# Start-up order of the weight hi/lo split for the first weight group on the scalar and vector engines

A Trainium2 kernel in raw Bass, reviewed for correctness before it was run.

## The reference

~~~python
import numpy as np
import jax
import jax.numpy as jnp
def _softmax(x, axis=-1):
    return jax.nn.softmax(x, axis=axis)
def _gelu(x):
    return jax.nn.gelu(x, approximate=True)
def _silu(x):
    return jax.nn.silu(x)
def _sigmoid(x):
    return jax.nn.sigmoid(x)
def _layernorm(x, axis=-1, eps=1e-05):
    m = jnp.mean(x, axis=axis, keepdims=True)
    v = jnp.var(x, axis=axis, keepdims=True)
    return (x - m) / jnp.sqrt(v + eps)
def _scatter_add(tgt, idx, src, axis=0):
    return tgt.at[idx].add(src)
def _segment_sum(src, seg, n):
    return jax.ops.segment_sum(src, seg, n)
kernel_name = 'mk_rec_standalone_d1_rec_r8_619559'
def setup_inputs(seed: int=0):
    np.random.seed(seed)
    _w = jnp.asarray
    def _rec_inputs():
        import jax
        import jax.numpy as jnp
        _rk = jax.random.key(seed)
        r_x = -0.00154741 + 1.00114 * jax.random.normal(jax.random.fold_in(_rk, 1), (512, 64), jnp.float32)
        return r_x
    r_x = _rec_inputs()
    def _L0_rec_setup():
        import jax, jax.numpy as jnp
        import numpy as np
        import itertools
        LN_EPS = 1e-05
        def _combo_idx(d):
            pairs = np.array(list(itertools.combinations(range(d), 2)), dtype=np.int32)
            trips = np.array(list(itertools.combinations(range(d), 3)), dtype=np.int32)
            return (pairs, trips)
        key = jax.random.key(seed)
        k1, k2 = jax.random.split(key)
        d, batch, out_dim = (64, 512, 512)
        total = d + d * (d - 1) // 2 + d * (d - 1) * (d - 2) // 6
        x = jax.random.normal(k1, (batch, d), dtype=jnp.float32)
        W = jax.random.normal(k2, (total, out_dim), dtype=jnp.float32) * (1.0 / np.sqrt(total))
        b = jnp.zeros((out_dim,), dtype=jnp.float32)
        gamma = jnp.ones((out_dim,), dtype=jnp.float32)
        beta = jnp.zeros((out_dim,), dtype=jnp.float32)
        return {'x': x, 'W': W, 'b': b, 'gamma': gamma, 'beta': beta}
    _L0_rec_all = _L0_rec_setup()
    _L0_rec_in = {k: v for k, v in _L0_rec_all.items() if k in ('W', 'b', 'gamma', 'beta')}
    del _L0_rec_all
    return {'r_x': r_x, 'L0_rec_W': _L0_rec_in['W'], 'L0_rec_b': _L0_rec_in['b'], 'L0_rec_gamma': _L0_rec_in['gamma'], 'L0_rec_beta': _L0_rec_in['beta']}
def reference(r_x, L0_rec_W, L0_rec_b, L0_rec_gamma, L0_rec_beta):
    import jax
    import jax.numpy as jnp
    def _L0_rec_ref(x, W, b, gamma, beta):
        import jax, jax.numpy as jnp
        import numpy as np
        import itertools
        LN_EPS = 1e-05
        def _combo_idx(d):
            pairs = np.array(list(itertools.combinations(range(d), 2)), dtype=np.int32)
            trips = np.array(list(itertools.combinations(range(d), 3)), dtype=np.int32)
            return (pairs, trips)
        d = x.shape[1]
        pairs, trips = _combo_idx(d)
        pw = x[:, pairs[:, 0]] * x[:, pairs[:, 1]]
        tp = x[:, trips[:, 0]] * x[:, trips[:, 1]] * x[:, trips[:, 2]]
        feats = jnp.concatenate([x, pw, tp], axis=1)
        h = feats @ W + b
        mu = jnp.mean(h, axis=-1, keepdims=True)
        var = jnp.var(h, axis=-1, keepdims=True)
        hn = (h - mu) * jax.lax.rsqrt(var + LN_EPS) * gamma + beta
        return jax.nn.relu(hn)
    y = _L0_rec_ref(r_x, L0_rec_W, L0_rec_b, L0_rec_gamma, L0_rec_beta)
    return y
_drawn_inputs = setup_inputs
def setup_inputs(seed=0):
    import zlib
    import numpy as np
    out = dict(_drawn_inputs(seed))
    spreads = {'L0_rec_b': (0.0, 0.1), 'L0_rec_gamma': (1.0, 0.2), 'L0_rec_beta': (0.0, 0.1)}
    factors = {}
    for name, (base, spread) in spreads.items():
        noise = np.random.default_rng([zlib.crc32(name.encode()), seed]).standard_normal(out[name].shape)
        drawn = base * np.exp(spread * noise) if base else spread * noise
        out[name] = jnp.asarray(drawn.astype(out[name].dtype))
    for name, factor in factors.items():
        out[name] = (out[name] * factor).astype(out[name].dtype)
    return out
~~~

## The kernel before

This version passed the check below.

~~~python
from contextlib import ExitStack
import concourse.bass as bass
from concourse import mybir
F32 = mybir.dt.float32
F32R = mybir.dt.float32r
ALU = mybir.AluOpType
ACT = mybir.ActivationFunctionType
EPS = 1e-5
D, BATCH, OUT = 64, 512, 512
P = 128
BT = BATCH // P
PAIRS = D * (D - 1) // 2
TRIPLES = D * (D - 1) * (D - 2) // 6
TOTAL = D + PAIRS + TRIPLES
PT = -(-PAIRS // P)
LEAD = PT * P - PAIRS
def n_pairs(i):
    return (D - 1 - i) * (D - 2 - i) // 2
def first_pair(i):
    return PAIRS - (D - i) * (D - 1 - i) // 2
def first_triple(i):
    return TOTAL - (D - i) * (D - 1 - i) * (D - 2 - i) // 6
MIN_TILES = 2
GROUPS = sum(n_pairs(i) >= MIN_TILES * P for i in range(D))
SEGMENTS = []
_tiles = 0
for _n in range(MIN_TILES, PT):
    _gs = [g for g in range(GROUPS) if n_pairs(GROUPS - 1 - g) // P == _n]
    SEGMENTS.append((_n, _gs[0], len(_gs), _tiles))
    _tiles += _n * len(_gs)
PAIR_TILE0 = _tiles
PACK_TILE0 = PAIR_TILE0 + PT
RUNS = [(0, D - LEAD, 0, None, None)]
_row = D - LEAD
for _i in range(D - 2):
    _rows = n_pairs(_i) % P if _i < GROUPS else n_pairs(_i)
    if _rows:
        RUNS.append((_row, _rows, first_triple(_i), _i, LEAD + first_pair(_i + 1)))
        _row += _rows
PACKED = _row
PACKS = -(-PACKED // P)
LAST_ROWS = PACKED - (PACKS - 1) * P
def pieces(tile):
    out = []
    for at, rows, w, x, p in RUNS:
        lo, hi = max(at, tile * P), min(at + rows, (tile + 1) * P)
        if lo < hi:
            out.append((lo - tile * P, hi - lo, w + lo - at, x, None if p is None else p + lo - at))
    return out
def pair_runs(tile):
    out = []
    for j in range(D - 1):
        at = LEAD + first_pair(j)
        lo, hi = max(at, tile * P), min(at + D - 1 - j, (tile + 1) * P)
        if lo < hi:
            out.append((lo - tile * P, hi - lo, j, j + 1 + lo - at))
    return out
RING = 8
GATHER = 4
FSLOTS = 8
SELECTED = MIN_TILES
PACK_BATCH = PT
BATCHES = -(-PACKS // PACK_BATCH)
LAST = 5
def feature_at(tile):
    return tile + RING if tile < FSLOTS else PT + tile
def selections():
    import numpy as np
    sel = np.zeros((D, SELECTED * 2 * P), np.float32)
    for f in range(SELECTED):
        for p0, rows, j, k in pair_runs(PT - 1 - f):
            for r in range(rows):
                sel[j, f * 2 * P + p0 + r] = 1.0
                sel[k + r, f * 2 * P + P + p0 + r] = 1.0
    return sel
def build(nc, x, x_t, sel, w, b, gamma, beta, out):
    ctx = ExitStack()
    with ctx:
        def sb(name, shape, dt=F32):
            return ctx.enter_context(nc.sbuf_tensor(name, shape, dt))
        def sem(name):
            return ctx.enter_context(nc.semaphore(name))
        p_hi = sb("p_hi", [P, PT, BATCH], F32R)
        p_lo = sb("p_lo", [P, PT, BATCH], F32R)
        w_raw = sb("w_raw", [P, 2, PT, OUT])
        w_hi = sb("w_hi", [P, RING, OUT], F32R)
        w_lo = sb("w_lo", [P, RING, OUT], F32R)
        left = sb("left", [P, GATHER, BATCH])
        right = sb("right", [P, GATHER, BATCH])
        prod = sb("prod", [P, GATHER, BATCH])
        acc = sb("acc", [P, BT, OUT])
        x_col = sb("x_col", [P, BT, D])
        b_all = sb("b_all", [P, OUT])
        gamma_all = sb("gamma_all", [P, OUT])
        beta_all = sb("beta_all", [P, OUT])
        stats = sb("stats", [P, BT, 6])
        mean_var = sb("mean_var", [P, BT, 2])
        small = sb("small", [P, BT, 6])
        psum = ctx.enter_context(nc.psum_tensor("psum", [P, 2 * BT, OUT], F32))
        p_list = nc.dram_tensor("p_list", (PT * P, BATCH), F32, kind="Internal").ap()
        consts_in = sem("consts_in")
        start_in = [sem("start_in_x"), sem("start_in_sel")]
        selected = sem("selected")
        factor_copied = sem("factor_copied")
        gathered = [sem(f"gathered{s}") for s in range(GATHER)]
        packed_gathered = [sem(f"packed_gathered{s}") for s in range(GATHER)]
        norm_in = sem("norm_in")
        ones_set = sem("ones_set")
        prod_ready = sem("prod_ready")
        p_stored = sem("p_stored")
        feat_hi = sem("feat_hi")
        p_ready = sem("p_ready")
        f_ready = sem("f_ready")
        w_landed = sem("w_landed")
        pack_landed = [sem(f"pack_landed{s}") for s in range(BATCHES)]
        hi_ready = sem("hi_ready")
        lo_ready = sem("lo_ready")
        w_used = sem("w_used")
        drained = sem("drained")
        all_summed = [sem(f"all_summed{m}") for m in range(BT)]
        ln_step = sem("ln_step")
        veps_ready = sem("veps_ready")
        root_ready = sem("root_ready")
        normed = sem("normed")
        relu_done = sem("relu_done")
        stored = sem("stored")
        block = ctx.enter_context(nc.Block())
        def gather_dmas(f):
            s = f % GATHER
            first, second = [], []
            if f < PT:
                tile = PT - 1 - f
                if tile == 0:
                    first.append((left[0:LEAD, s, :], x_t[D - LEAD:D, :]))
                for p0, rows, j, k in pair_runs(tile):
                    first.append((left[p0:p0 + rows, s, :], x_t[j:j + 1, :].to_broadcast([rows, BATCH])))
                    second.append((right[p0:p0 + rows, s, :], x_t[k:k + rows, :]))
                return first, second
            for p0, rows, _, i, q in pieces(f - PT):
                if i is None:
                    first.append((left[p0:p0 + rows, s, :], x_t[0:rows, :]))
                else:
                    first.append((left[p0:p0 + rows, s, :], x_t[i:i + 1, :].to_broadcast([rows, BATCH])))
                    second.append((right[p0:p0 + rows, s, :], p_list[q:q + rows, :]))
            return first, second
        GATHER_DONE = [None] * SELECTED
        for f in range(SELECTED, PT + PACKS):
            signal = (gathered if f < PT else packed_gathered)[f % GATHER]
            earlier = max([v for s, v in GATHER_DONE[SELECTED:] if s is signal], default=0)
            GATHER_DONE.append((signal, earlier + 16 * sum(map(len, gather_dmas(f)))))
        ONES = {PT - 1: 1, PT: 2}
        def row_of_full(g, n):
            a = g + (D - GROUPS)
            return TOTAL - a * (a - 1) * (a - 2) // 6 - n * P
        def result(m):
            return (right, prod)[m // 2][:, m % 2, :]
        @block.sync
        def _(sp):
            def load(row, n, buf):
                src = w[bass.ds(row, n * P), :].rearrange("(t p) o -> p t o", p=P)
                sp.dma_start(w_raw[:, buf, 0:n, :], src).then_inc(w_landed, 16)
            sp.dma_start(left[0:D, SELECTED, :], x_t).then_inc(start_in[0], 16)
            before = []
            for n, g0, count, k0 in SEGMENTS:
                before += [k0 + n * c for c in range(count)]
            for n, g0, count, k0 in SEGMENTS:
                peel = 2 if g0 == 0 else 1
                for g in range(g0, g0 + peel):
                    if g >= 1:
                        sp.wait_ge(w_landed, 16 * g)
                    if g >= 2:
                        sp.wait_ge(lo_ready, before[g - 1])
                    load(row_of_full(g, n), n, g % 2)
                if count > peel:
                    with sp.Fori(g0 + peel, g0 + count) as g:
                        sp.wait_ge(w_landed, g * 16)
                        sp.wait_ge(lo_ready, (g - (g0 + 1)) * n + k0)
                        load(row_of_full(g, n), n, g % 2)
            sp.wait_ge(w_landed, 16 * GROUPS)
            sp.wait_ge(lo_ready, before[GROUPS - 1])
            sp.dma_start(w_raw[:, GROUPS % 2, :, :], w[D - LEAD:D - LEAD + PT * P, :].rearrange("(t p) o -> p t o", p=P)).then_inc(w_landed, 16)
            sp.wait_ge(p_stored, 16 * PT)
            for f in range(PT, PT + PACKS):
                sp.wait_ge(prod_ready, f - GATHER + 1)
                for dst, src in gather_dmas(f)[1]:
                    sp.dma_start(dst, src).then_inc(GATHER_DONE[f][0], 16)
            for m in range(BT):
                sp.wait_ge(relu_done, m + 1)
                sp.dma_start(out[m * P:(m + 1) * P, :], result(m)).then_inc(stored, 16)
            sp.wait_ge(stored, 16 * BT)
        @block.gpsimd
        def _(pool):
            def ones(f, value):
                nc.gpsimd.memset(right[0:(LEAD if f < PT else D - LEAD), f % GATHER, :], 1.0).then_inc(ones_set, 1)
            def gather(f):
                if f == SELECTED:
                    pool.wait_ge(selected, SELECTED)
                if f >= GATHER:
                    pool.wait_ge(prod_ready, f - GATHER + 1)
                if f in ONES:
                    ones(f, 1.0)
                for dst, src in sum(gather_dmas(f), []) if f < PT else []:
                    pool.dma_start(dst, src).then_inc(GATHER_DONE[f][0], 16)
            def store(f):
                tile = PT - 1 - f
                pool.wait_ge(prod_ready, f + 1)
                if f:
                    pool.wait_ge(p_stored, 16 * f)
                pool.dma_start(p_list[tile * P:(tile + 1) * P, :], prod[:, f % GATHER, :]).then_inc(p_stored, 16)
            for f in range(SELECTED, PT):
                gather(f)
                store(f - 2)
            pool.dma_start(gamma_all[:], gamma.to_broadcast([P, OUT])).then_inc(norm_in, 16)
            pool.dma_start(beta_all[:], beta.to_broadcast([P, OUT])).then_inc(norm_in, 16)
            for f in range(PT - 2, PT):
                store(f)
            gather(PT)
            for batch in range(BATCHES):
                pool.wait_ge(lo_ready, PAIR_TILE0 + PT * batch)
                for tile in range(PACK_BATCH * batch, min(PACKS, PACK_BATCH * (batch + 1))):
                    for p0, rows, row, _, _ in pieces(tile):
                        pool.dma_start(w_raw[p0:p0 + rows, (GROUPS + 1 + batch) % 2, tile % PACK_BATCH, :],
                                     w[row:row + rows, :]).then_inc(pack_landed[batch], 16)
        @block.scalar
        def _(act):
            def split_hi(raw, k, rows=P):
                act.wait_ge(w_used, k + 1)
                nc.scalar.copy(w_hi[0:rows, k % RING, :], raw).then_inc(hi_ready, 1)
            act.dma_start(right[0:D, SELECTED, 0:SELECTED * 2 * P], sel).then_inc(start_in[1], 16)
            act.dma_start(x_col[:], x.rearrange("(m p) d -> p m d", p=P)).then_inc(consts_in, 16)
            act.dma_start(b_all[:], b.to_broadcast([P, OUT])).then_inc(consts_in, 16)
            for f in range(SELECTED):
                act.wait_ge(selected, f + 1)
                nc.scalar.copy(right[:, f, :], psum[:, BT + 2 * f + 1, :]).then_inc(factor_copied, 1)
            for n, g0, count, k0 in SEGMENTS:
                with act.Fori(g0, g0 + count) as g:
                    act.wait_ge(w_landed, g * 16 + 16)
                    for t in range(n):
                        split_hi(w_raw[:, g % 2, n - 1 - t, :], (g - g0) * n + (k0 + t))
            act.wait_ge(w_landed, 16 * (GROUPS + 1))
            def gather_left(f):
                act.wait_ge(prod_ready, f - GATHER + 1)
                for dst, src in gather_dmas(f)[0]:
                    act.dma_start(dst, src).then_inc(GATHER_DONE[f][0], 16)
            def gather_lefts(at):
                for j in range(PACKS):
                    if at == (0 if j < GATHER else feature_at(j - GATHER) + 1):
                        gather_left(PT + j)
            for t in range(PT):
                split_hi(w_raw[:, GROUPS % 2, t, :], PAIR_TILE0 + t)
                gather_lefts(t)
            for batch in range(BATCHES):
                tiles = range(PACK_BATCH * batch, min(PACKS, PACK_BATCH * (batch + 1)))
                act.wait_ge(pack_landed[batch], 16 * sum(len(pieces(t)) for t in tiles))
                for tile in tiles:
                    rows = P if tile < PACKS - 1 else LAST_ROWS
                    split_hi(w_raw[0:rows, (GROUPS + 1 + batch) % 2, tile % PACK_BATCH, :], PACK_TILE0 + tile, rows)
                    gather_lefts(PT + tile)
            for m in range(BT):
                act.wait_ge(veps_ready, m + 1)
                nc.scalar.activation(small[:, m, 1:2], small[:, m, 0:1], ACT.Sqrt).then_inc(root_ready, 1)
                act.wait_ge(normed, m + 1)
                o = result(m)
                nc.scalar.activation(o, o, ACT.Relu).then_inc(relu_done, 1)
        @block.vector
        def _(dve):
            dve.sem_inc(drained, 2 * BT)
            steps = [0]
            def after(ins):
                steps[0] += 1
                ins.then_inc(ln_step, 1)
                dve.wait_ge(ln_step, steps[0])
            def split_lo(raw, k, rows=P):
                dve.wait_ge(hi_ready, k + 1)
                nc.vector.tensor_tensor(w_lo[0:rows, k % RING, :], raw, w_hi[0:rows, k % RING, :].bitcast(F32),
                                        ALU.subtract).then_inc(lo_ready, 1)
            def multiply(f, rows=P):
                s = f % GATHER
                if f >= SELECTED:
                    dve.wait_ge(*GATHER_DONE[f])
                else:
                    dve.wait_ge(factor_copied, f + 1)
                if f in ONES:
                    dve.wait_ge(ones_set, ONES[f])
                if GATHER <= f < PT + GATHER:
                    dve.wait_ge(p_stored, 16 * (f - GATHER + 1))
                if f >= GATHER:
                    dve.wait_ge(prod_ready, f - GATHER + 1)
                nc.vector.tensor_tensor(prod[0:rows, s, :], left[0:rows, s, :] if f >= SELECTED else psum[:, BT + 2 * f, :], right[0:rows, s, :], ALU.mult).then_inc(prod_ready, 1)
                dve.wait_ge(prod_ready, f + 1)
            def split(f, hi, lo, ready, rows=P):
                s = f % GATHER
                nc.vector.tensor_copy(hi, prod[0:rows, s, :]).then_inc(feat_hi, 1)
                dve.wait_ge(feat_hi, f + 1)
                nc.vector.tensor_tensor(lo, prod[0:rows, s, :], hi.bitcast(F32), ALU.subtract).then_inc(ready, 1)
            def build_p(f):
                tile = PT - 1 - f
                multiply(f)
                split(f, p_hi[:, tile, :], p_lo[:, tile, :], p_ready)
            def drain(g, tiles, first=False):
                dve.wait_ge(w_used, tiles + RING)
                for m in range(BT):
                    if not first:
                        dve.wait_ge(drained, g * BT + (BT + m + 1))
                    nc.vector.scalar_tensor_tensor(
                        out=acc[:, m, :], in0=psum[:, (g % 2) * BT + m, :], scalar=x_col[:, m, bass.ds((GROUPS - 1) - g, 1)],
                        in1=b_all[:] if first else acc[:, m, :], op0=ALU.mult, op1=ALU.add).then_inc(drained, 1)
            def lo_of_group(g, n, g0, k0):
                for t in range(n):
                    split_lo(w_raw[:, g % 2, n - 1 - t, :], (g - g0) * n + (k0 + t))
            for f in range(SELECTED):
                build_p(f)
            for n, g0, count, k0 in SEGMENTS:
                peel = 2 if g0 == 0 else 0
                if peel:
                    lo_of_group(0, n, g0, k0)
                    lo_of_group(1, n, g0, k0)
                    dve.wait_ge(consts_in, 32)
                    drain(0, n, first=True)
                with dve.Fori(g0 + peel, g0 + count) as g:
                    lo_of_group(g, n, g0, k0)
                    drain(g - 1, (g - g0) * n + k0)
                build_p(n)
            def packed_lo(tile):
                rows = P if tile < PACKS - 1 else LAST_ROWS
                split_lo(w_raw[0:rows, (GROUPS + 1 + tile // PACK_BATCH) % 2, tile % PACK_BATCH, :], PACK_TILE0 + tile, rows)
            def packed_feature(tile):
                rows = P if tile < PACKS - 1 else LAST_ROWS
                f, s = PT + tile, tile % FSLOTS
                multiply(f, rows)
                dve.wait_ge(w_used, RING + (PAIR_TILE0 if tile < FSLOTS else PACK_TILE0 - FSLOTS) + tile + 1)
                split(f, p_hi[0:rows, s, :], p_lo[0:rows, s, :], f_ready, rows)
            for t in range(PT):
                split_lo(w_raw[:, GROUPS % 2, t, :], PAIR_TILE0 + t)
                if t == 0:
                    drain(GROUPS - 1, PAIR_TILE0)
                for tile in range(FSLOTS):
                    if feature_at(tile) == t:
                        packed_feature(tile)
            for tile in range(PACKS):
                packed_lo(tile)
                if tile >= FSLOTS:
                    packed_feature(tile)
            dve.wait_ge(norm_in, 32)
            dve.wait_ge(prod_ready, PT + PACKS)
            for m in range(BT):
                dve.wait_ge(all_summed[m], 1)
                h = acc[:, m, :]
                o = result(m)
                veps, root, y, yy, c, rstd = (small[:, m, c:c + 1] for c in range(6))
                dve.wait_ge(drained, (GROUPS + 1) * BT + m + 1)
                after(nc.vector.tensor_tensor(h, psum[:, (GROUPS % 2) * BT + m, :], h, ALU.add))
                after(nc.vector.bn_stats(stats[:, m, :], h))
                after(nc.vector.bn_aggr(mean_var[:, m, :], stats[:, m, :]))
                nc.vector.tensor_scalar(veps, mean_var[:, m, 1:2], EPS, None, ALU.add).then_inc(veps_ready, 1)
                after(nc.vector.scalar_tensor_tensor(out=o, in0=h, scalar=mean_var[:, m, 0:1], in1=gamma_all[:], op0=ALU.subtract, op1=ALU.mult))
                dve.wait_ge(root_ready, m + 1)
                after(nc.vector.reciprocal(y, root))
                after(nc.vector.scalar_tensor_tensor(out=yy, in0=y, scalar=veps, in1=y, op0=ALU.mult, op1=ALU.mult))
                after(nc.vector.tensor_scalar(c, yy, -0.5, 1.5, ALU.mult, ALU.add))
                after(nc.vector.tensor_tensor(rstd, y, c, ALU.mult))
                nc.vector.scalar_tensor_tensor(out=o, in0=o, scalar=rstd, in1=beta_all[:], op0=ALU.mult, op1=ALU.add).then_inc(normed, 1)
        @block.tensor
        def _(pe):
            assert FSLOTS % RING == 0
            pe.sem_inc(w_used, RING)
            pe.wait_ge(start_in[0], 16)
            pe.wait_ge(start_in[1], 16)
            for c in range(2 * SELECTED):
                last = nc.tensor.matmul(psum[:, BT + c, :], right[0:D, SELECTED, c * P:(c + 1) * P], left[0:D, SELECTED, :],
                                        start=True, stop=True)
                if c % 2:
                    last.then_inc(selected, 1)
            def k_tile(hi, lo, k, bank, start, stop, rows=P, batch_tiles=range(BT)):
                wh = w_hi[0:rows, k % RING, :]
                wl = w_lo[0:rows, k % RING, :]
                for m in batch_tiles:
                    cols = slice(m * P, (m + 1) * P)
                    nc.tensor.matmul(psum[:, bank + m, :], hi[:, cols], wh, start=start, stop=False)
                    nc.tensor.matmul(psum[:, bank + m, :], hi[:, cols], wl, start=False, stop=False)
                    last = nc.tensor.matmul(psum[:, bank + m, :], lo[:, cols], wh, start=False, stop=stop)
                return last
            for n, g0, count, k0 in SEGMENTS:
                with pe.Fori(g0, g0 + count) as g:
                    pe.wait_ge(drained, g * BT + BT)
                    for t in range(n):
                        k = (g - g0) * n + (k0 + t)
                        if n == MIN_TILES or t == n - 1:
                            pe.wait_ge(p_ready, t + 1)
                        pe.wait_ge(lo_ready, k + 1)
                        last = k_tile(p_hi[:, PT - 1 - t, :], p_lo[:, PT - 1 - t, :], k, (g % 2) * BT, t == 0, t == n - 1)
                        last.then_inc(w_used, 1)
            bank = (GROUPS % 2) * BT
            pe.wait_ge(p_ready, PT)
            pe.wait_ge(drained, (GROUPS + 1) * BT)
            for t in range(PT):
                pe.wait_ge(lo_ready, PAIR_TILE0 + t + 1)
                k_tile(p_hi[:, t, :], p_lo[:, t, :], PAIR_TILE0 + t, bank, t == 0, False).then_inc(w_used, 1)
            def packed(tile, at):
                pe.wait_ge(f_ready, tile + 1)
                pe.wait_ge(lo_ready, tile + (PACK_TILE0 + 1))
                k_tile(p_hi[:, at % FSLOTS, :], p_lo[:, at % FSLOTS, :], PACK_TILE0 + at, bank, False, False).then_inc(w_used, 1)
            rounds = (PACKS - LAST) // FSLOTS
            with pe.Fori(0, rounds * FSLOTS, FSLOTS) as tile:
                for at in range(FSLOTS):
                    packed(tile + at, at)
            for tile in range(rounds * FSLOTS, PACKS - LAST):
                packed(tile, tile)
            for m in range(BT):
                for tile in range(PACKS - LAST, PACKS):
                    rows = P if tile < PACKS - 1 else LAST_ROWS
                    if m == 0:
                        pe.wait_ge(f_ready, tile + 1)
                        pe.wait_ge(lo_ready, PACK_TILE0 + tile + 1)
                    last = k_tile(p_hi[0:rows, tile % FSLOTS, :], p_lo[0:rows, tile % FSLOTS, :], PACK_TILE0 + tile, bank,
                                  False, tile == PACKS - 1, rows, [m])
                last.then_inc(all_summed[m], 1)
def kernel(r_x, L0_rec_W, L0_rec_b, L0_rec_gamma, L0_rec_beta):
    import concourse.bacc as bacc
    import numpy as np
    from concourse.bass_utils import run_bass_kernel_spmd
    nc = bacc.Bacc("TRN2", target_bir_lowering=False, num_devices=1)
    r_x = np.asarray(r_x)
    arrays = {
        "x": np.ascontiguousarray(r_x),
        "x_t": np.ascontiguousarray(r_x.T),
        "sel": selections(),
        "w": np.ascontiguousarray(L0_rec_W),
        "b": np.ascontiguousarray(L0_rec_b).reshape(1, -1),
        "gamma": np.ascontiguousarray(L0_rec_gamma).reshape(1, -1),
        "beta": np.ascontiguousarray(L0_rec_beta).reshape(1, -1),
    }
    args = [nc.dram_tensor(name, a.shape, mybir.dt.from_np(a.dtype), kind="ExternalInput").ap() for name, a in arrays.items()]
    args.append(nc.dram_tensor("out", (BATCH, OUT), F32, kind="ExternalOutput").ap())
    build(nc, *args)
    result = run_bass_kernel_spmd(nc, [arrays], core_ids=[0])
    return result.results[0]["out"]
~~~

## The change

The first weight group needs only its own DMA before it can be split into its float32r high part and its low part. The two pair tiles built by the selection matmuls must wait for two other loads and for the tensor engine. This version splits group 0 before the selected factors are copied on the scalar engine and before the first two pair tiles are built on the vector engine. The scalar loop over the first segment then starts at group 1, and the vector peel keeps only group 1, so every group is still split exactly once.

~~~diff
--- before.py
+++ after.py
@@ -228,16 +228,20 @@
                 nc.scalar.copy(w_hi[0:rows, k % RING, :], raw).then_inc(hi_ready, 1)
             act.dma_start(right[0:D, SELECTED, 0:SELECTED * 2 * P], sel).then_inc(start_in[1], 16)
             act.dma_start(x_col[:], x.rearrange("(m p) d -> p m d", p=P)).then_inc(consts_in, 16)
             act.dma_start(b_all[:], b.to_broadcast([P, OUT])).then_inc(consts_in, 16)
+            def hi_of_group(g, n, g0, k0):
+                act.wait_ge(w_landed, g * 16 + 16)
+                for t in range(n):
+                    split_hi(w_raw[:, g % 2, n - 1 - t, :], (g - g0) * n + (k0 + t))
+            hi_of_group(0, *SEGMENTS[0][:2], 0)
             for f in range(SELECTED):
                 act.wait_ge(selected, f + 1)
                 nc.scalar.copy(right[:, f, :], psum[:, BT + 2 * f + 1, :]).then_inc(factor_copied, 1)
             for n, g0, count, k0 in SEGMENTS:
-                with act.Fori(g0, g0 + count) as g:
-                    act.wait_ge(w_landed, g * 16 + 16)
-                    for t in range(n):
-                        split_hi(w_raw[:, g % 2, n - 1 - t, :], (g - g0) * n + (k0 + t))
+                peel = 1 if g0 == 0 else 0
+                with act.Fori(g0 + peel, g0 + count) as g:
+                    hi_of_group(g, n, g0, k0)
             act.wait_ge(w_landed, 16 * (GROUPS + 1))
             def gather_left(f):
                 act.wait_ge(prod_ready, f - GATHER + 1)
                 for dst, src in gather_dmas(f)[0]:
@@ -307,14 +311,14 @@
                         in1=b_all[:] if first else acc[:, m, :], op0=ALU.mult, op1=ALU.add).then_inc(drained, 1)
             def lo_of_group(g, n, g0, k0):
                 for t in range(n):
                     split_lo(w_raw[:, g % 2, n - 1 - t, :], (g - g0) * n + (k0 + t))
+            lo_of_group(0, *SEGMENTS[0][:2], 0)
             for f in range(SELECTED):
                 build_p(f)
             for n, g0, count, k0 in SEGMENTS:
                 peel = 2 if g0 == 0 else 0
                 if peel:
-                    lo_of_group(0, n, g0, k0)
                     lo_of_group(1, n, g0, k0)
                     dve.wait_ge(consts_in, 32)
                     drain(0, n, first=True)
                 with dve.Fori(g0 + peel, g0 + count) as g:
~~~

## The check

The check is the build for the chip, then a run in the instruction-level simulator with its race detector on. The run must end, and the outputs must be finite and agree with the reference within bounds. The ways it can end:

A. it passes
B. a data race: two accesses to the same memory (SBUF, PSUM or DRAM) that nothing orders, a PSUM bank conflict among them
C. a semaphore race: a wait that different increments can meet, or an increment or clear that is not ordered with a wait and can change what the wait sees
D. deadlock or hang: instructions wait on each other for ever, whether the build finds the cycle, the simulator stops, or the run times out
E. NaN or inf turns up in an output or on the way
F. wrong values: finite, but they differ from the reference by more than the check allows
G. a read of memory that was never written or still holds another tile's data, or an access out of bounds
H. the build refuses the kernel: no space, an operand or instruction that the hardware rules do not allow, or a check of the builder such as low-precision accumulation
I. the chip stops the program with an error

## The review, before the run

**Arguments and trip counts.** `SEGMENTS[0]` is (2, 0, 5, 0), because groups 0 to 4 have 276 to 378 pairs. So `*SEGMENTS[0][:2], 0` binds n=2, g0=0, k0=0, and k takes the values 0 and 1.
- On the scalar engine, `Fori(g0 + peel, g0 + count)` becomes Fori(1, 5) with k from 2 to 9. Later segments keep peel 0.
- On the vector engine, group 0 is split early, group 1 in the peel, and groups 2 to 4 in the loop.
- `hi_ready` and `lo_ready` therefore still rise by one per tile in the order of k. No tile is split twice or left out.
- `split_hi`, `split_lo` and `lo_of_group` are defined before their new calls.

**Deadlock.** The scalar engine now waits first on `w_landed` 16.
- The sync engine issues that load right after the `x_t` load, with no wait in front.
- `w_used` 1 and 2 come from `pe.sem_inc(w_used, RING)`, the first tensor-engine instruction, which itself waits on nothing.
- The vector engine waits for `hi_ready` 1 and 2, which need only those two things. It then goes on to `factor_copied`.
- The selection matmuls wait only on `start_in`. Both of those DMAs are issued ahead of any new wait, so `selected` arrives whatever the splits do. There is no cycle.

**Order formerly implied by `lo_ready`: the place that deserves the least trust.** Before the change, `lo_ready` 1 also meant that both selected pair tiles were built. It no longer does.
- Feature reads: for n == MIN_TILES the tensor engine runs `pe.wait_ge(p_ready, t + 1)` at every tile. Group 0 reads `p_hi[:, 15]` after `p_ready` 1 and `p_hi[:, 14]` after `p_ready` 2. `p_ready` rides on the low-part subtract, which is issued after the wait on `feat_hi`, so both halves are covered.
- PSUM: the selection uses banks 4 to 7. Group 0 writes banks 0 to 3, so it may overlap the scalar read of bank 7 or the vector read of bank 6 without sharing a bank.
- Group 1 writes banks 4 to 7, and its `drained` wait of 8 is met from the start by `dve.sem_inc(drained, 2 * BT)`. The tensor engine has by then passed `p_ready` 2. That means `multiply(1)` has read bank 6, after `factor_copied` 2 covered banks 5 and 7. In addition, `lo_ready` 3 comes only from `lo_of_group(1)`, which follows both `build_p` calls.

**`w_raw` reuse.** Group 2 can now be loaded into buffer 0 sooner, once `w_landed` is 32 and `lo_ready` is 2. `lo_ready` 2 means the vector engine has read both tiles of group 0. The scalar engine read them earlier through `hi_ready` 2. The overwrite is ordered.

**`w_hi` and `w_lo`.** Slots 0 and 1 get their first write here, and nothing read them before. The tensor engine reads them after `lo_ready` k+1, which chains through `hi_ready` to the scalar write. Reuse at k=8 still waits for `w_used` 9.

**`left`, `right` and `prod`.** Selection staging is in slot 2, factor copies are in slots 0 and 1, and the new early work touches none of them. The pool engine still waits on `selected` before it overwrites slot 2.

**Semaphores.** Each of `hi_ready`, `lo_ready`, `w_used` and `drained` has one incrementing engine. Each weight DMA is issued only after the previous one's full `w_landed` count, so a partial count of a later transfer cannot meet the scalar wait. `drain(0)` still asks for `w_used` 10, which two tiles plus RING supply.

**Shapes, dtypes and numerics.** Static index 0 was already used in the vector peel, and static slots were used by the scalar pair tiles. The split is the same arithmetic on the same bytes, and accumulation order on the tensor engine does not change.

Every suspicion closes on an existing wait.

A 94%, B 2%, C 1%, D 1%, E 0.3%, F 0.7%, G 0.5%, H 0.4%, I 0.1%

Forecast: A.

## The result

The version passed the check.

## Which parts matter

Each of these was run through the same check:

- the change without its part at lines 236 to 239 (from `with act.Fori(g0, g0 + count) as g:`) of the kernel before: failed with a data race ("RaceCondition: Single-core race (core 0) / READ(w_raw) without proper synchronization with prior op WRITE(w_raw) that updates w_landed to 48, but this READ only waited on w_landed >= 16. The prior op is SDMA packets on HWDGE queue of SP (qSPDynamicHW) engines 0,1,2,3,4,5,6,7,8,9,10,11,12,13,14,15 (#3 on engine 0). / Prior Instruction I-99 :  SP DMACopy out=[dt.float32@w_raw_set:R[SP_tmp_75][[16384, 128], [512, 2], [1, 512]], R64[SP_bcreg0_lo:SP_bcreg0_hi]] in=[dt.float32@w_set:R[SP_tmp_97][[512, 128], [65536, 2], [1, 512]], R64[SP_bcreg0_lo:SP_bcreg0_hi]")
- the change without its part at lines 311 to 311 (from `for f in range(SELECTED):`) of the kernel before: read memory that it had not written, or went out of bounds ("RuntimeError: Attempt to read data for sbuf tensor w_lo (id: 10) accessed memory that's uninitialized")

## Why

The work moves, but each group is still split once and in the order of k. `SEGMENTS[0]` is (2, 0, 5, 0), so group 0 has the tiles k = 0 and 1. The scalar engine does them in `hi_of_group(0, *SEGMENTS[0][:2], 0)`, and its loop, now `act.Fori(g0 + peel, g0 + count)`, starts at g = 1 with k = 2. The vector engine does them before `build_p`, and its peel keeps only group 1. `hi_ready` and `lo_ready` therefore still count one per tile.

Two runs show that both halves of this accounting carry weight.

**The loop start on the scalar engine.** Without the change to that loop, group 0 is split early and again at g = 0. The first split lets the vector engine raise `lo_ready` to 2, and the sync engine then loads group 2 into buffer 0. Its waits are `w_landed` 32 and `lo_ready` (2 − 1)·2 + 0 = 2.

The second split reads buffer 0 after waiting only for `w_landed` 16. The tool named this pair: a write "that updates w_landed to 48", the third load, against a read that "only waited on w_landed >= 16". By reading, `hi_ready` would also run two ahead, so the vector wait for k = 2 could pass before slot 2 was written. No message shows that part.

**The early call on the vector engine.** With the line in front of `for f in range(SELECTED):` left out and the old call still removed, nothing splits group 0 into `w_lo`. The first `lo_ready` then comes from k = 2 and slot 2. The tensor engine takes it as k = 0 and reads slot 0. The run failed on exactly this tensor: "sbuf tensor w_lo (id: 10) accessed memory that's uninitialized".

In the complete version, reuse of `w_raw` is ordered. `lo_ready` 2 follows the vector reads of group 0, and these follow the scalar reads through `dve.wait_ge(hi_ready, k + 1)`.

**Features.** `lo_ready` 1 used to come after both `build_p` calls, and now it comes before them. The reads of `p_hi` and `p_lo` are held by `if n == MIN_TILES or t == n - 1:` and `pe.wait_ge(p_ready, t + 1)`, which wait at both tiles of a two-tile group. With `t == n - 1` alone, tile 0 of group 0 could be read before it was built (not run).

**PSUM.** The selection matmuls fill banks 4 to 7, and group 0 writes banks 0 to 3. Group 1 writes banks 4 to 7 with its `drained` wait of 8 already met, so that wait orders nothing here. The order comes from `p_ready` 2 in group 0 and from `lo_ready` 3, both after the last reads of those banks.

**Deadlock.** The early scalar wait needs only the first weight load, which the sync engine issues without a wait, and `pe.sem_inc(w_used, RING)`. The two `start_in` loads are issued before any new wait, so the selection matmuls depend on neither split.

The runs do not test the `p_ready` and PSUM arguments alone. They also do not try the early call with the old vector call left in place, or the early scalar call left out.

## On a chip

No run on a chip is shown, so neither the order under real engine timing nor any time saved is measured. Group 0 can now write banks 0 to 3 while the vector and scalar engines still read banks 6 and 7; the Trainium skill's page "PSUM — Partial Sum Buffer" reports different banks as clean, so nothing shown points to a collision.

## The review in hindsight

The forecast was right. The step that the failing runs bear out is the count under trip counts: k = 0 and 1 in the early calls, `Fori(1, 5)` from k = 2, "No tile is split twice or left out." The two failing runs are these two cases: the kept scalar loop splits group 0 twice, and the missing vector call leaves it out.

The `w_raw` paragraph also gave the order that the first failing run breaks, that group 2 may be loaded once `w_landed` is 32 and `lo_ready` is 2.

The review trusted least the order that `lo_ready` used to imply, and closed it with `p_ready`, the bank numbers and `lo_ready` 3. It was right not to rely on the `drained` wait of 8 for group 1, which is met from the start. No run above isolates that place, so its reading there stands on the code and on the pass of the whole version. No real flaw shows in it.

## What to carry to other kernels

When one trip of a loop is peeled and moved earlier, check that each engine taking part both gains the early call and loses the old one. A trip done twice read a buffer after its reload had been let go, and a trip dropped let a counting semaphore stand for the wrong tile and exposed an unwritten slot. Then list what the moved increment used to imply by its place in program order, and find for each item that is still needed another wait that orders it.
